# A change to a kernel

A Trainium2 kernel in raw Bass. Each change is traced through the code before it is run; then its result is given, and at the end why.

## The inputs

The reference program's inputs, by name, type and shape:

~~~text
x: float32 [3125, 256]
src: int32 [100000]
dst: int32 [100000]
L0_gnn_w_in: float32 [256, 256]
L0_gnn_b_in: float32 [256]
L0_gnn_ln1_g: float32 [2, 256]
L0_gnn_ln1_b: float32 [2, 256]
L0_gnn_ln2_g: float32 [2, 256]
L0_gnn_ln2_b: float32 [2, 256]
L0_gnn_wq: float32 [2, 256, 256]
L0_gnn_bq: float32 [2, 256]
L0_gnn_wk: float32 [2, 256, 256]
L0_gnn_bk: float32 [2, 256]
L0_gnn_wv: float32 [2, 256, 256]
L0_gnn_bv: float32 [2, 256]
L0_gnn_wo: float32 [2, 256, 256]
L0_gnn_bo: float32 [2, 256]
L0_gnn_w1: float32 [2, 256, 1024]
L0_gnn_b1: float32 [2, 1024]
L0_gnn_w2: float32 [2, 1024, 256]
L0_gnn_b2: float32 [2, 256]
L0_ffn_Wr: float32 [256, 8]
L0_ffn_br: float32 [8]
L0_ffn_W1: float32 [8, 256, 512]
L0_ffn_b1: float32 [8, 512]
L0_ffn_W2: float32 [8, 512, 256]
L0_ffn_b2: float32 [8, 256]
L0_ffn_gamma: float32 [256]
L0_ffn_beta: float32 [256]
~~~

## The kernel

This version passes the check below. Parts that the changes do not touch are left out, as marked.

~~~python
from contextlib import ExitStack
import concourse.bass as bass
from concourse import mybir
ALU = mybir.AluOpType
ACT = mybir.ActivationFunctionType
AX = mybir.AxisListType
F32 = mybir.dt.float32
BF16 = mybir.dt.bfloat16
I32 = mybir.dt.int32
U32 = mybir.dt.uint32
N, D, E = 3125, 256, 100000
H, DH = 8, 32
LAYERS, FFN = 2, 1024
NEXP, FE, TOPK = 8, 512, 2
EPS = 1e-5
CAPACITY = float(-(-(N * 125) // (NEXP * 100)))
P = 128
TN = 125
NT = N // TN
BT = 5
NBATCH = NT // BT
# ... lines 22 to 26 left out
NGRP = -(-NB // G)
# ... lines 28 to 38 left out
ROW = 2 * D
OWN = D - 2 * H
WOFF = D - H
MC = ROW - OWN
QC = D + H
QT = 26
RING = SLOTS * QD * ROW
# ... lines 46 to 52 left out
def hold(eng, sem, value, passed):
    eng.wait_ge(sem, value)
    eng.sem_inc(passed, 1)
# ... lines 56 to 58 left out
    def did(self, ins):
        ins.then_inc(self.sem, 1)
        self.n += 1
        return self.n
    def sync(self, eng, n=None):
        eng.wait_ge(self.sem, self.base + (self.n if n is None else n))
PASSES = {
    "in": ["norm", "turn", "proj", "norm", "turn", "qkv"],
    "mid": ["agg", "turn", "proj", "norm", "turn", "mlp", "norm", "turn", "qkv"],
    "last": ["agg", "turn", "proj", "norm", "turn", "mlp", "norm"],
    "moe": ["take", "turn", "mlp", "norm"],
}
def count(kind, *names):
    return sum(s in names for s in PASSES[kind])
# ... lines 73 to 79 stand in the diff
def program(nc, A, out):
    ctx = ExitStack()
    with ctx, nc.allow_non_contiguous_dma(reason="index tables and columns of vectors, once"):
        def sb(name, shape, dt=F32):
            return ctx.enter_context(nc.sbuf_tensor(name, shape, dt))
        def sem(name):
            return ctx.enter_context(nc.semaphore(name))
# ... lines 87 to 92 left out
        kv_table = scratch("kv_table", [N, ROW])
        kv_table2 = scratch("kv_table2", [N, ROW])
# ... lines 95 to 123 left out
        g_col = sb("g_col", [P, 4, 2])
# ... lines 125 to 129 left out
        ones = sb("ones", [P, P])
        half = sb("half", [P, BT])
        small = sb("small", [P, 64])
        stat = sb("stat", [TN, BT, 6])
# ... lines 134 to 137 left out
        def part(n, p=P):
            nonlocal o
            v = ring[0:p, o:o + n]
            o += n
            return v
        kv_b = part(BT * ROW, TN).rearrange("p (j c) -> p j c", j=BT)
        tok = part(BT * D, TN).rearrange("p (j c) -> p j c", j=BT)
        tok_T = part(2 * BT * TN).rearrange("p (a n) -> p a n", a=2)
        x_in = part(BT * D, TN).rearrange("p (j c) -> p j c", j=BT)
# ... lines 147 to 153 stand in the diff
        qr = part(BT * QC, TN).rearrange("p (j c) -> p j c", j=BT)
        o = at_tokens
        tokens = part(NT * D, TN).rearrange("p (t c) -> p t c", t=NT)
        at_late = o
        own_v = part(BT * D, TN).rearrange("p (j c) -> p j c", j=BT)
        home = part(BT * MC, TN).rearrange("p (j c) -> p j c", j=BT)
        w_up = part(2 * FFN).rearrange("p (a n) -> p a n", a=2)
        w_down = part(FFN // P * D).rearrange("p (f n) -> p f n", f=FFN // P)
        at_up = o
        up_T = part(FFN // P * BT * TN).rearrange("p (f n) -> p f n", f=FFN // P)
        at_rest = o
        assert o <= RING
        h_spare = kv_b.rearrange("p j c -> p (j c)")[:, 0:BT * D].rearrange("p (j c) -> p j c", j=BT)
        h_n = {"mid": x_in, "last": h_spare, "moe": h_spare}
        o = at_up
        l_max = part(4 * NB, H).rearrange("p (a b) -> p a b", a=4)
        l_ge = part(4 * H, HB).rearrange("p (a e h) -> p a e h", a=2, e=2)
        assert o <= at_rest
        o = at_rest
        l_first = part(2 * MC, HB).rearrange("p (a c) -> p a c", a=2)
        l_home = part(2 * MC, HB).rearrange("p (a c) -> p a c", a=2)
        l_same = part(2 * NB, HB).rearrange("p (a b) -> p a b", a=2)
        assert o <= RING
        o = at_late
        e_hot = part(NT * NB // 2, TN).bitcast(BF16).rearrange("p (t b) -> p t b", t=NT)
        e_step = part(NT * P // 2, TN).bitcast(BF16).rearrange("p (t b) -> p t b", t=NT)
        e_quads = part(NB * 2 * QD).bitcast(I32)
        e_rix = part(NB).bitcast(U32)
        e_iota = part(NB)
        e_cnt, e_c127, e_c0, e_base, e_nv1, e_first, e_cont, e_one, e_pass, e_t0, e_t1 = (part(NB) for _ in range(11))
# ... lines 184 to 222 left out
        bank = [ctx.enter_context(nc.psum_tensor(f"bank{i}", [P, 512], F32)) for i in range(8)]
# ... lines 224 to 227 left out
        S = {n: sem(n) for n in (
            "sp_passed", "pool_passed", "dve_passed", "act_passed", "pe_passed", "pool_const", "dst_in", "src_in", "ends_in", "pads", "zeroed", "prep", "prep_pe", "cuts_made", "ql_out", "quads_out",
            "rows_ix", "rows_in", "hots", "slot_ix", "quads_in", "pens_made", "pens_out", "pad_out",
            "w_in_dma", "w_pe", "w_dve", "w_step", "kv_out", "h_out", "q_out", "q_in", "out_done", "pass_over", "edges_over",
            "pens_in", "spread", "near", "hot_q", "q_ready", "q_used", "self_copied", "score",
            "chain", "lanes", "ends_kept", "weights", "z_sum", "w_ready", "wpos_near", "wpos", "agg", "evac", "agg_out0", "agg_out1", "agg_out2", "agg_out3", "ix_staged", "home_ix",
# ... lines 234 to 242 stand in the diff
        b2_rows = x_in[:, 0:TOPK, :]
        MLP_CUT = ((0, 3 * TN), (3 * TN, 2 * TN))
        def batches(eng, kind, one, between=None):
            if kind == "in":
                for it in range(NBATCH):
                    one(it, it == NBATCH - 1)
                    if between:
                        between(it)
            else:
                with eng.Fori(0, NBATCH - 1) as it:
                    one(it, False)
                one(NBATCH - 1, True)
# ... lines 255 to 263 left out
        vec, ten, sca, gps, syn = nc.vector, nc.tensor, nc.scalar, nc.gpsimd, nc.sync
        @block.sync
        def _(sp):
            sp.dma_start(o_dst, A["dst"].rearrange("(p c) -> p c", p=TN)).then_inc(S["dst_in"], 16)
            ends_of = A["dst"][0:FULLB * EBLK].rearrange("(b e) -> b e", e=EBLK)
# ... lines 269 to 271 left out
            sp.dma_start(o_src, A["src"].rearrange("(p c) -> p c", p=TN)).then_inc(S["src_in"], 16)
            def load_w(kind, layer):
                todo = []
                if kind == "in":
                    todo += [(w_sq[:, :, :], A["L0_gnn_w_in"].rearrange("(a p) n -> p a n", p=P)),
                             (bias_sq[:, :], A["L0_gnn_b_in"].rearrange("(a n) -> a n", a=1).to_broadcast([TN, D]))]
                else:
                    todo += [(w_sq[:, :, :], A["L0_gnn_wo"][layer].rearrange("(a p) n -> p a n", p=P)),
                             (bias_sq[:, :], A["L0_gnn_bo"][layer:layer + 1, :].to_broadcast([TN, D])),
                             (w_up[:, :, :], A["L0_gnn_w1"][layer].rearrange("(a p) n -> p a n", p=P)),
                             (up_bias[:, :], A["L0_gnn_b1"][layer].rearrange("(f p) -> p f", p=P)),
                             (w_down[:, :, :], A["L0_gnn_w2"][layer].rearrange("(f p) n -> p f n", p=P)),
                             (bias_down[:, :], A["L0_gnn_b2"][layer:layer + 1, :].to_broadcast([TN, D])),
                             (g_col[:, 2, :], A["L0_gnn_ln2_g"][layer].rearrange("(a p) -> p a", p=P)),
                             (g_col[:, 3, :], A["L0_gnn_ln2_b"][layer].rearrange("(a p) -> p a", p=P))]
                if kind in ("in", "mid"):
# ... lines 288 to 294 stand in the diff
                    sp.dma_start(o_, i_).then_inc(S["w_in_dma"], 16)
            def q_tiles(at, n):
                sp.dma_start(qs[:, bass.ds(at * QC, n * QC)].rearrange("p (t c) -> p t c", c=QC),
                             q_tab.rearrange("(t p) c -> p t c", p=P)[:, bass.ds(at, n), :]).then_inc(S["q_in"], 16)
            def dense(kind):
                s, no = PS[kind], PASS_NO[kind]
                n_tok, n_used = count(kind, "turn") * BT, count(kind, "proj", "mlp") * BT
                def rows(t, it, c0=0, c1=None):
                    return t.rearrange("(t p) c -> p t c", p=TN)[:, bass.ds(it * BT, BT), c0:c1]
                def load_x(it):
                    sp.dma_start(x_in[:, :, :], rows(A["x"], it)).then_inc(s["x_late" if kind == "last" else "x_in"], 16)
                def load_h(it):
                    sp.dma_start(h_n[kind][:, :, :], rows(h_dram, it)).then_inc(s["x_in"], 16)
                def load_v(it):
                    sp.dma_start(own_v[:, :, :], rows(kv_in, it, D, ROW)).then_inc(s["x_in"], 16)
                def batch(it, last):
                    if not last:
                        if kind == "in":
                            hold(sp, s["tok"], it * n_tok + BT, S["sp_passed"])
                            load_x(it + 1)
                        if kind in ("mid", "last"):
                            hold(sp, s["tok"], it * n_tok + BT, S["sp_passed"])
                            load_v(it + 1)
                            hold(sp, s["bank_free"], it * n_used + BT + 3, S["sp_passed"])
                            load_h(it + 1)
                        if kind == "last":
                            hold(sp, s["stat"], it * (2 * BT) + 2 * BT, S["sp_passed"])
                            load_x(it + 1)
                    if kind in ("in", "mid"):
                        for j in range(BT):
                            hold(sp, s["kvc"], it * BT + j + 1, S["sp_passed"])
                            sp.dma_start(kv_out.rearrange("(t p) c -> p t c", p=TN)[:, bass.ds(it * BT + j, 1), :],
                                         kv_b[:, j:j + 1, :]).then_inc(S["kv_out"], 16)
# ... lines 328 to 333 left out
                    else:
                        sp.dma_start(rows(h_dram, it), h_b[:, :, :]).then_inc(S["h_out"], 16)
                        if kind in ("in", "mid"):
                            sp.dma_start(rows(q_tab[0:N, :], it), qf).then_inc(S["q_out"], 16)
# ... lines 338 to 343 left out
                def between(it):
# ... lines 345 to 349 left out
                    if it == 1:
# ... lines 351 to 355 left out
                        for b in range(G):
                            n = len(range(b, NB, G))
                            rows_of = pens_d[b:b + (n - 1) * G + 1:G, :].rearrange("(a g) e -> a g e", a=1)
                            sp.dma_start(pens[LANES + b * H:LANES + (b + 1) * H, 0:n * P].rearrange("p (g e) -> p g e", e=P),
                                         rows_of.to_broadcast([H, n, P])).then_inc(S["pens_in"], 16)
# ... lines 361 to 363 left out
                sp.sem_inc(s["out_free"], 1)
# ... lines 365 to 387 left out
            def edges(layer):
                def put(b, i):
                    hold(sp, S["evac"], b + layer * NB + 1, S["sp_passed"])
# ... lines 391 to 403 left out
            load_w("mid", 0)
# ... lines 405 to 410 left out
            dense("mid")
            kv_in = kv_table2
            edges(1)
            sp.wait_ge(S["edges_over"], 2)
            load_w("last", 1)
            firsts(1)
            dense("last")
# ... lines 418 to 426 stand in the diff
                ex = sp.value_load(exp_ix[0:1, i:i + 1], min_val=0, max_val=NEXP - 1)
                sp.dma_start(w_up[:, :, i * FE:(i + 1) * FE], A["L0_ffn_W1"].rearrange("x (a p) n -> p (x a) n", p=P)[:, bass.ds(ex * 2, 2), :]).then_inc(r, 16)
                sp.dma_start(up_bias[:, i * f:(i + 1) * f], A["L0_ffn_b1"].rearrange("x (f p) -> p (x f)", p=P)[:, bass.ds(ex * f, f)]).then_inc(r, 16)
                sp.dma_start(w_down[:, i * f:(i + 1) * f, :], A["L0_ffn_W2"].rearrange("x (f p) n -> p (x f) n", p=P)[:, bass.ds(ex * f, f), :]).then_inc(r, 16)
                sp.dma_start(b2_rows[:, i, :], A["L0_ffn_b2"][bass.ds(ex, 1), :].to_broadcast([TN, D])).then_inc(r, 16)
            dense("moe")
        @block.gpsimd
        def _(pool):
# ... lines 435 to 452 left out
            def quad_rows(b0, b1):
                for b in range(b0, b1):
                    gps.indirect_dma_start(out=e_quads[:, b * 2 * QD:(b + 1) * 2 * QD], out_offset=None, in_=quads,
                                           in_offset=bass.IndirectOffsetOnAxis(ap=e_rix[:, b:b + 1], axis=0)).then_inc(S["quads_in"], 16)
            def dense(kind):
                s, n_norm = PS[kind], count(kind, "norm")
                def homes(it):
                    gps.tensor_copy(stage_h[:, :], home_ix[:, bass.ds(it * BT, BT)]).then_inc(S["ix_staged"], 1)
                    hold(pool, S["ix_staged"], it + {"mid": NGRP + 1, "last": 2 * NGRP + NBATCH + 1}[kind], S["pool_passed"])
                    for j in range(BT):
                        gps.indirect_dma_start(out=home[:, j, :], out_offset=None, in_=agg_d[0:NB * P, :],
                                               in_offset=bass.IndirectOffsetOnAxis(ap=stage_h[:, j:j + 1], axis=0)).then_inc(s["home"], 16)
                def batch(it, last):
# ... lines 466 to 468 left out
                    for k in range(n_norm):
                        hold(pool, s["stat"], it * (n_norm * BT) + (k + 1) * BT, S["pool_passed"])
                        gps.tensor_scalar(rs[:, :], mv[:, :, 1], EPS, 1.0, ALU.add, ALU.mult).then_inc(s["rs_step"], 1)
                        hold(pool, s["rs_step"], it * n_norm + k + 1, S["pool_passed"])
                        gps.tensor_tensor(rs[:, :], rs[:, :], half[0:TN, :], ALU.pow).then_inc(s["rs_ready"], 1)
# ... lines 474 to 516 left out
            pool.wait_ge(S["h_out"], NBATCH * 16)
            pool.wait_ge(S["q_out"], NBATCH * 16)
# ... lines 519 to 525 left out
            pool.wait_ge(S["h_out"], 2 * NBATCH * 16)
            pool.wait_ge(S["q_out"], 2 * NBATCH * 16)
# ... lines 528 to 533 left out
        def _(pe):
            pe.wait_ge(S["prep"], PREP_LESS)
            for t in range(NT):
                for a in range(2):
                    mm = ten.matmul(bank[3][0:TN, 480 + t:481 + t], n_less[:, a, t * TN:(t + 1) * TN], ones_b[0:LB, 0:1], start=(a == 0), stop=(a == 1))
            mm.then_inc(S["prep_pe"], 1)
            def slots_of_cuts():
                for t in range(NT):
                    pe.wait_ge(S["hots"], 2 * t + 2)
                    mm = ten.matmul(bank[2][:, 0:NB], e_step[:, t, :], e_hot[:, t, :], start=(t == 0), stop=(t == NT - 1))
                mm.then_inc(S["prep_pe"], 1)
                pe.wait_ge(S["prep"], PREP_CNT)
                ten.matmul(bank[3][:, 0:NB], row127, e_cnt, start=True, stop=True).then_inc(S["prep_pe"], 1)
                ten.matmul(bank[3][:, NB:2 * NB], row0, e_cnt, start=True, stop=True).then_inc(S["prep_pe"], 1)
                ten.matmul(bank[2][:, NB:2 * NB], shift, e_cnt, start=True, stop=True).then_inc(S["prep_pe"], 1)
                pe.wait_ge(S["prep"], PREP_SPREAD)
                for a in range(2):
                    mm = ten.transpose(bank[2][0:HB, a * P:(a + 1) * P], e_cnt[:, a * HB:(a + 1) * HB], ident[:, :])
                mm.then_inc(S["prep_pe"], 1)
                pe.wait_ge(S["prep"], PREP_ROWS)
                for n, x in enumerate((contn_row, e_t0, e_t1)):
                    for a in range(2):
                        mm = ten.transpose(bank[3][0:HB, (n * 2 + a) * H:(n * 2 + a + 1) * H], x[0:H, a * HB:(a + 1) * HB], ident[0:H, 0:H])
                for a in range(2):
                    mm = ten.transpose(bank[2][0:HB, a * P:(a + 1) * P], e_nrel[:, a * HB:(a + 1) * HB], ident[:, :])
                mm.then_inc(S["prep_pe"], 1)
            def fold(kind):
                pe.wait_ge(S["w_in_dma"], 16 * W_TOTAL[kind])
                mm = None
# ... lines 563 to 569 stand in the diff
                            mm = ten.matmul(bank[6][:, f:f + 1], w_up[:, a, f * P:(f + 1) * P], g_col[:, 3, a:a + 1], start=(a == 0), stop=(a == 1))
                mm.then_inc(S["w_pe"], 1)
            def dense(kind, between=None):
                s = PS[kind]
                n_turn, n_mm = count(kind, "turn") * BT, count(kind, "proj", "mlp", "qkv") * BT
                n_used = count(kind, "proj", "mlp") * BT
                n_mlp = FFN // P * 2
                FREE = [2, 3, 3, 4, 5]
                def batch(it, last):
                    turn = used = kvc = 0
                    for stage in PASSES[kind]:
                        if stage == "turn":
                            for j in range(BT):
                                pe.wait_ge(s["tok"], it * n_turn + turn + j + 1)
                                if j >= 2:
                                    pe.wait_ge(s["evac"], it * n_turn + turn + j - 1)
                                for a in range(2):
                                    mm = ten.transpose(bank[j % 2][:, a * TN:(a + 1) * TN], tok[:, j, a * P:(a + 1) * P], ident[0:TN, 0:TN])
# ... lines 588 to 593 stand in the diff
                                o_ = bank[4 + j % 3][0:TN, 0:D]
                                for a in range(2):
                                    mm = ten.matmul(o_, tok_T[:, a, j * TN:(j + 1) * TN], w_sq[:, a, :], start=(a == 0), stop=(a == 1))
                                mm.then_inc(s["mm"], 1)
                            used += BT
                        elif stage == "mlp":
                            pe.wait_ge(s["evac"], it * n_turn + turn)
                            for n in range(n_mlp):
                                f, (c0, cn) = n // 2, MLP_CUT[n % 2]
                                if n >= 4:
                                    pe.wait_ge(s["gelu"], it * n_mlp + n - 3)
                                for a in range(2):
                                    mm = ten.matmul(bank[n % 4][:, 0:cn], w_up[:, a, f * P:(f + 1) * P], tok_T[:, a, c0:c0 + cn], start=(a == 0), stop=(a == 1))
                                mm.then_inc(s["up"], 1)
                            pe.wait_ge(s["gelu"], it * n_mlp + n_mlp)
                            for j in range(BT):
                                pe.wait_ge(s["bank_free"], it * n_used + used + FREE[j])
                                o_ = bank[4 + j % 3][0:TN, 0:D]
                                for f in range(FFN // P):
                                    mm = ten.matmul(o_, up_T[:, f, j * TN:(j + 1) * TN], w_down[:, f, :], start=(f == 0), stop=(f == FFN // P - 1))
                                mm.then_inc(s["mm"], 1)
                            used += BT
                        elif stage == "qkv":
                            for j in range(BT):
                                pe.wait_ge(s["evac"], it * n_turn + turn - BT + j + 1)
# ... lines 619 to 627 stand in the diff
                g0, b0 = layer * NGRP, layer * NB
                def spread(k, i, n, fresh=False):
                    if not fresh:
                        hold(pe, S["near"], n * 2, S["pe_passed"])
                    ten.matmul(b_hot, ident_b[0:G, i:i + 1].to_broadcast([G, P]),
                               pens[0:G, bass.ds(k * P, P)], start=True, stop=True).then_inc(S["spread"], 1)
                def queries(i, n, t, fresh=False):
# ... lines 635 to 637 left out
                    for a in range(2):
                        mm = ten.matmul(b_q[i % 2][:, 0:QC], hot_q[:, i % 4, a * P:(a + 1) * P], qs[:, bass.ds(t * QC + a * QC, QC)],
                                        start=(a == 0), stop=(a == 1))
                    mm.then_inc(S["q_ready"], 1)
                def sums(par, i, n, fresh=False):
# ... lines 643 to 645 left out
                    if not fresh:
                        pe.wait_ge(S["evac"], n - 1)
                    for j in range(QD):
                        lo = OWN if j == 0 else D
                        mm = ten.matmul(b_acc[i % 2][:, lo - OWN:MC], hot_w[:, i % 4, :], chunk[:, s, j, lo:ROW], start=(j == 0), stop=(j == QD - 1), skip_group_check=True)
                    mm.then_inc(S["agg"], 1)
                def maxima(k, nk, n):
                    hold(pe, S["chain"], (k + g0) * CHAIN + (2 if n == 1 else 5), S["pe_passed"])
                    if n == 1:
                        mm = ten.transpose(b_ch[0:nk * H, 0:P], top[:, 0:nk * H], ident[:, :])
                    else:
                        mm = ten.transpose(b_ch[:, P:P + nk * H], m_lane[0:nk * H, :], ident[0:nk * H, 0:nk * H])
# ... lines 658 to 664 left out
                def step(k, par, tk, tn, first, nk, nn):
                    if nn:
                        t = tiles_of((k + 1) * G + 2, G if nn == G else nn - 2)
                    if not nn:
                        pe.wait_ge(S["near"], (b0 + NB) * 2)
# ... lines 670 to 683 left out
                pe.wait_ge(S["q_in"], (layer + 1) * (NBATCH + 1) * 16)
# ... lines 685 to 699 left out
            def links(layer):
# ... lines 701 to 711 left out
                for a in range(2):
                    for c in range(2):
                        mm = ten.matmul(bank[2 + a][0:HB, 0:MC], l_same[:, c, a * HB:(a + 1) * HB], l_first[:, c, :], start=(c == 0), stop=(c == 1))
# ... lines 715 to 724 left out
            fold("mid")
            pe.wait_ge(S["w_dve"], 2)
            dense("mid")
# ... lines 728 to 730 left out
            fold("last")
            pe.wait_ge(S["w_dve"], 3)
            dense("last")
            pe.wait_ge(S["pass_over"], 3)
            for a in range(2):
                for t in range(NT):
                    mm = ten.matmul(bank[0][:, a:a + 1], tokens[:, t, a * P:(a + 1) * P], ones[0:TN, 0:1], start=(t == 0), stop=(t == NT - 1))
            mm.then_inc(S["route_pe"], 1)
            pe.wait_ge(S["route_dma"], 64)
            pe.wait_ge(S["route"], R_MEAN)
# ... lines 741 to 747 stand in the diff
            dense("moe")
        @block.scalar
        def _(act):
            def dense(kind):
                s = PS[kind]
                n_turn, n_mm = count(kind, "turn") * BT, count(kind, "proj", "mlp", "qkv") * BT
                n_mlp = FFN // P * 2
                def batch(it, last):
                    turn = mm = 0
                    for stage in PASSES[kind]:
                        if stage == "turn":
                            for j in range(BT):
                                act.wait_ge(s["turned"], it * n_turn + turn + j + 1)
                                sca.activation(tok_T[:, :, j * TN:(j + 1) * TN], bank[j % 2][:, 0:2 * TN].rearrange("p (a n) -> p a n", a=2), ACT.Copy).then_inc(s["evac"], 1)
                            turn += BT
                        elif stage == "mlp":
                            for n in range(n_mlp):
# ... lines 765 to 781 stand in the diff
            def edges(layer):
                g0, b0 = layer * NGRP, layer * NB
                def node_near(i, n, fresh=False):
                    if not fresh:
                        hold(act, S["q_ready"], n - 3, S["act_passed"])
                    act.wait_ge(S["spread"], n + 1)
                    for a in range(2):
                        sca.activation(hot_q[:, i % 4, a * P:(a + 1) * P], b_hot, ACT.Abs, bias=row_of[:, a:a + 1]).then_inc(S["near"], 1)
                def node_hot(i, n):
                    act.wait_ge(S["near"], n * 2 + 2)
                    sca.activation(hot_q[:, i % 4, :], hot_q[:, i % 4, :], ACT.Relu, bias=ones[:, 0:1], scale=-1.0).then_inc(S["hot_q"], 1)
                def copy_self(par, i, n):
                    act.wait_ge(S["q_ready"], n + 1)
                    sca.activation(s5[:, par, i, :, QD], b_q[i % 2][:, D:QC], ACT.Copy).then_inc(S["self_copied"], 1)
                def place(b, i, n, fresh=False):
                    if not fresh:
                        hold(act, S["agg"], n - 3, S["act_passed"])
                    sca.activation(hot_w[:, i % 4, :], iota_f[:, 0:P], ACT.Abs, bias=nwpos[:, bass.ds(b, 1)]).then_inc(S["wpos_near"], 1)
                    act.wait_ge(S["wpos_near"], n + 1)
                    sca.activation(hot_w[:, i % 4, :], hot_w[:, i % 4, :], ACT.Relu, bias=ones[:, 0:1], scale=-1.0).then_inc(S["wpos"], 1)
                def evacuate(k, i, n, fresh=False):
                    if not fresh:
                        hold(act, S[f"agg_out{i % 4}"], k * (G // 4 * 16) + (layer * (NB // 4) + i // 4) * 16, S["act_passed"])
                    act.wait_ge(S["agg"], n + 1)
                    sca.activation(stage_o[:, i % 4, :], b_acc[i % 2][:, 0:MC], ACT.Copy).then_inc(S["evac"], 1)
                def ahead(k1, par1, i, nn, fresh=False):
                    n = k1 * G + (b0 + i)
# ... lines 809 to 813 left out
                def step(k, par, tk, tn, first, nk, nn):
# ... lines 815 to 819 left out
                    sca.activation(mtab[0:nk * H, :, bass.ds(k, 1)], m_lane[0:nk * H, ::P - 1].rearrange("p (e a) -> p e a", a=1), ACT.Copy).then_inc(S["ends_kept"], 1)
                    sca.activation(pen_now[:, :], pens[LANES:P, bass.ds((k + 1) * P if nn else 0, P + 1)], ACT.Copy).then_inc(S["ends_kept"], 1)
# ... lines 822 to 825 left out
                    sca.activation(w_of[par][:, 0:nk], s5[:, par, 0:nk, :, 0:QD].rearrange("p b h j -> p b j h"), ACT.Exp).then_inc(S["weights"], 1)
                    sca.activation(mine[:, :, 0, OWN:WOFF], s5[:, par, 0:nk, :, QD], ACT.Exp).then_inc(S["weights"], 1)
# ... lines 828 to 851 left out
            def links(layer):
                act.wait_ge(S["l_dve"], layer * L_DVE + L_ARG)
                sca.activation(l_max[:, 2:4, :], l_max[:, 2:4, :], ACT.Exp).then_inc(S["l_act"], 1)
# ... lines 855 to 861 left out
            for n, (at, i_, w, b_) in enumerate(((R_E1, 8, NEXP, 58), (R_E2, 16, NEXP, 58), (R_E3, 60, TOPK, 58))):
                act.wait_ge(S["route"], at)
                sca.activation(small[0:1, i_:i_ + w], small[0:1, i_:i_ + w], ACT.Exp, bias=small[0:1, b_:b_ + 1]).then_inc(S["route_act"], 1)
            dense("moe")
        @block.vector
        def _(v):
            tt, ts = vec.tensor_tensor, vec.tensor_scalar
            st = Steps(S["prep"])
            def do(ins):
                st.did(ins)
                st.sync(v)
# ... lines 873 to 904 left out
            def slots_of_cuts():
# ... lines 906 to 983 left out
                v.sem_inc(S["pens_made"], 1)
            def homes_of_nodes():
                do(tt(e_big.rearrange("p (t b) -> p t b", t=NT), e_hot, e_base[0:TN, :].rearrange("p (a b) -> p a b", a=1).to_broadcast([TN, NT, NB]), ALU.mult))
# ... lines 987 to 990 left out
                v.sem_inc(S["home_ix"], 1)
            def edges_of_slots():
# ... lines 993 to 997 left out
                do(vec.scalar_tensor_tensor(out=e_v, in0=e_v, scalar=1.0, in1=e_nv1.rearrange("p (b a) -> p b a", a=1).to_broadcast([P, NB, QD]), op0=ALU.add, op1=ALU.is_equal))
# ... lines 999 to 1002 left out
            def between(it):
                if it == 0:
                    slots_of_cuts()
                elif it == 1:
                    homes_of_nodes()
                elif it == NBATCH - 1:
                    edges_of_slots()
                    v.wait_ge(S["pens_in"], 2 * G * 16)
                    do(vec.tensor_copy(pen_now[:, :], pens[LANES:P, 0:P + 1]))
            def fold(kind):
                w = S["w_step"]
                n0 = {"in": 0, "mid": W_STEPS["in"], "last": W_STEPS["in"] + W_STEPS["mid"]}[kind]
                ws = Steps(w, n0)
# ... lines 1016 to 1023 stand in the diff
                    ws.sync(v)
                    ws.did(ts(row_qkv[:, 0:D], row_qkv[:, 0:D], sc, None, ALU.mult))
                if kind in ("mid", "last"):
                    ws.did(tt(up_bias[:, :], up_bias[:, :], bank[6][:, 0:FFN // P], ALU.add))
                    for a in range(2):
                        ws.did(ts(w_up[:, a, :], w_up[:, a, :], g_col[:, 2, a:a + 1], None, ALU.mult))
                ws.sync(v)
                assert ws.n == W_STEPS[kind], ws.n
                v.sem_inc(S["w_dve"], 1)
            def dense(kind, between=None):
                s = PS[kind]
                n_tok, n_mm = count(kind, "turn") * BT, count(kind, "proj", "mlp", "qkv") * BT
                n_used = count(kind, "proj", "mlp") * BT
                n_norm = count(kind, "norm")
                n_x = {"in": 16, "mid": 32, "last": 32, "moe": 16}[kind]
                def tokens_of(it):
                    return tokens[:, bass.ds(it * BT, BT), :]
                def norm(it, no, src, dst, ready, st, begun=False):
                    if not begun:
                        for j in range(BT):
                            st.did(vec.bn_stats(stat[:, j, :], src[:, j, :]))
                    hold(v, st.sem, st.base + st.n, S["dve_passed"])
                    for j in range(BT):
                        vec.bn_aggr(mv[:, j, :], stat[:, j, :]).then_inc(s["stat"], 1)
                    v.wait_ge(s["stat"], it * (n_norm * BT) + (no + 1) * BT)
                    v.wait_ge(s["rs_ready"], it * n_norm + no + 1)
# ... lines 1050 to 1057 left out
                def head(it):
                    st = Steps(s["head"], it * H_STEPS[kind])
                    if kind != "moe":
                        v.wait_ge(s["x_in"], it * n_x + n_x)
                    if kind in ("mid", "last"):
                        v.wait_ge(s["home"], it * (BT * 16) + BT * 16)
                    if kind == "in":
                        norm(it, 0, x_in, tok, s["tok"], st)
                    elif kind == "moe":
                        for j in range(BT):
                            vec.tensor_copy(tok[:, j, :], tokens[:, bass.ds(it * BT + j, 1), :].rearrange("p a c -> p (a c)")).then_inc(s["tok"], 1)
                        v.wait_ge(s["tok"], it * n_tok + BT)
                        st.did(bias(tokens_of(it), bias_down))
                    else:
# ... lines 1072 to 1080 left out
                        for j in range(BT):
                            tt(tok[:, j, :].rearrange("p (h d) -> p d h", h=H), own_v[:, j, :].rearrange("p (d h) -> p d h", h=H),
                               den[:, j:j + 1, :].to_broadcast([TN, DH, H]), ALU.mult).then_inc(s["tok"], 1)
                        st.did(bias(h_n[kind], bias_sq))
                    assert st.n == H_STEPS[kind], (kind, st.n)
                def batch(it, last):
# ... lines 1087 to 1089 left out
                    tiles = tokens_of(it) if kind in ("last", "moe") else None
                    stages = PASSES[kind][1:]
                    def next_head():
                        if not last:
                            v.wait_ge(s["evac"], it * n_tok + n_tok)
                            head(it + 1)
                    v.wait_ge(s["out_free"], it + 1)
                    if kind == "moe":
                        next_head()
                    for k, stage in enumerate(stages):
                        if stage in ("proj", "mlp"):
                            if k == 1 and kind != "in":
                                v.wait_ge(s["head"], it * H_STEPS[kind] + H_STEPS[kind])
                            x = tiles if kind == "moe" else h_b
# ... lines 1104 to 1108 left out
                            for j in range(BT):
                                v.wait_ge(s["mm"], it * n_mm + mm + j + 1)
# ... lines 1111 to 1113 left out
                                elif kind == "moe":
                                    ins = tt(tiles[:, j, :], tiles[:, j, :], r, ALU.add)
                                elif stage == "proj":
# ... lines 1117 to 1119 left out
                                ins.then_inc(s["bank_free"], 1)
# ... lines 1121 to 1125 left out
                            hold(v, s["bank_free"], it * n_used + used + 3, S["dve_passed"])
                        elif stage == "norm":
                            feeds = k + 1 < len(stages)
                            src = tiles if kind == "moe" else h_b
                            dst = tok if feeds else h_b if kind == "moe" else tiles
                            norm(it, norms, src, dst, s["tok"] if feeds else None, st, begun=True)
                            norms += 1
                            if feeds:
                                turns += 1
                                if "mlp" in stages[k:]:
                                    v.wait_ge(s["tok"], it * n_tok + turns * BT)
                                    st.did(bias(h_b, bias_down)); st.sync(v)
                                    if kind == "last":
                                        v.wait_ge(s["x_late"], it * 16 + 16)
                                        st.did(tt(h_b[:, :, :], h_b[:, :, :], x_in[:, :, :], ALU.add)); st.sync(v)
                                if turns == n_tok // BT:
                                    next_head()
# ... lines 1143 to 1150 stand in the diff
                    if kind == "moe":
                        v.wait_ge(s["x_in"], it * n_x + n_x)
                        gain, shift = bank[7][0:TN, 0:D], bank[7][0:TN, D:2 * D]
                        for x, op in ((gain, ALU.mult), (shift, ALU.add)):
                            for j in range(BT):
                                st.did(tt(h_b[:, j, :], h_b[:, j, :], x, op))
                            st.sync(v)
                        st.did(tt(h_b[:, :, :], h_b[:, :, :], h_n[kind][:, :, :], ALU.add)); st.sync(v)
# ... lines 1159 to 1164 stand in the diff
            def edges(layer):
                g0, b0 = layer * NGRP, layer * NB
                def scores(par, i, turn, n):
                    s = par * G + i
                    v.wait_ge(gath[s], turn * (QD * 16) + (layer * uses(s) + 1) * QD * 16)
                    v.wait_ge(S["self_copied"], n + 1)
                    k_ = chunk[:, s, :, 0:D]
                    q = b_q[i % 2][:, 0:D].rearrange("p (a w) -> p a w", a=1).to_broadcast([P, QD, D])
# ... lines 1173 to 1177 left out
                def weigh(par, i):
                    val = chunk[:, par * G + i, :, D:ROW].rearrange("p j (d h) -> p j d h", h=H)
                    w = w_of[par][:, i].rearrange("p j (a h) -> p j a h", a=1).to_broadcast([P, QD, DH, H])
                    tt(val, val, w, ALU.mult).then_inc(S["w_ready"], 1)
                def step(k, par, tk, tn, first, nk, nn):
                    n = k * G + b0
# ... lines 1184 to 1187 left out
                    ch.did(tt(s[:, :, :, 0:QD], s[:, :, :, 0:QD], pen[:, :, 0:QD].rearrange("p b (a j) -> p b a j", a=1).to_broadcast([P, nk, H, QD]), ALU.add))
# ... lines 1189 to 1193 left out
                    ch.did(tt(s[:, :, :, QD], s[:, :, :, QD], pen[:, :, QD:QD + 1].to_broadcast([P, nk, H]), ALU.add))
# ... lines 1195 to 1223 left out
                v.wait_ge(S["evac"], (layer + 1) * NB)
                v.sem_inc(S["edges_over"], 1)
            def links(layer):
# ... lines 1227 to 1249 left out
                for e, x in enumerate((l_first, l_home)):
# ... lines 1251 to 1253 left out
                    ls.did(tt(x, x, l_ge[:, :, e, :].rearrange("p a (c h) -> p a c h", c=1).to_broadcast([HB, 2, MC // H, H]), ALU.mult))
# ... lines 1255 to 1265 left out
            fold("mid")
            dense("mid")
            edges(1)
            links(1)
            fold("last")
            dense("last")
            st = Steps(S["route"])
            def col(c, n=NEXP):
                return small[0:1, c:c + n]
            def softmax_top(x, e_no, n=NEXP):
                do(vec.tensor_reduce(col(58, 1), col(x, n), AX.X, ALU.max))
                do(ts(col(58, 1), col(58, 1), -1.0, None, ALU.mult))
                assert st.n == (R_E1, R_E2, R_E3)[e_no], (e_no, st.n)
                v.wait_ge(S["route_act"], e_no + 1)
                do(vec.tensor_reduce(col(59, 1), col(x, n), AX.X, ALU.add))
                do(vec.reciprocal(col(59, 1), col(59, 1)))
            v.wait_ge(S["route_pe"], 1)
# ... lines 1283 to 1289 stand in the diff
            do(ts(col(24), col(16), CAPACITY, None, ALU.is_gt))
            do(ts(col(16), col(16), CAPACITY, None, ALU.max))
            do(vec.reciprocal(col(16), col(16)))
            do(ts(col(16), col(16), CAPACITY, -1.0, ALU.mult, ALU.add))
            do(tt(col(16), col(16), col(24), ALU.mult))
            do(ts(col(16), col(16), 1.0, None, ALU.add))
            do(tt(col(16), col(16), col(8), ALU.mult))
            softmax_top(16, 1)
            do(ts(col(16), col(16), col(59, 1), None, ALU.mult))
            for i in range(TOPK):
                do(vec.tensor_reduce(col(60 + i, 1), col(16), AX.X, ALU.max))
                do(ts(col(24), col(16), col(60 + i, 1), None, ALU.is_equal))
                do(ts(col(32), col(24), -99.0, 99.0, ALU.mult, ALU.add))
                do(tt(col(24), col(24), iota_f[0:1, 0:NEXP], ALU.mult))
                do(tt(col(32), col(32), col(24), ALU.add))
                do(vec.tensor_reduce(col(40 + i, 1), col(32), AX.X, ALU.min))
                do(ts(col(24), iota_f[0:1, 0:NEXP], col(40 + i, 1), -10.0, ALU.is_equal, ALU.mult))
                do(tt(col(16), col(16), col(24), ALU.add))
            vec.tensor_copy(exp_ix[:, :], col(40, TOPK)).then_inc(S["chosen"], 1)
            softmax_top(60, 2, TOPK)
            do(ts(col(62, TOPK), col(60, TOPK), col(59, 1), None, ALU.mult))
            assert st.n == R_TOPW, st.n
            v.wait_ge(S["route_pe"], 4)
# ... lines 1313 to 1339 left out
~~~

## The check

Each version is built for the chip and then run in the instruction-level simulator with its race detector on. The run must end, and the outputs must be finite and agree with the reference within bounds. A version can fail by a data race, a semaphore race, a deadlock, NaN or inf, wrong values, a read of memory that it has not written, or a refusal by the build. The simulator fills memory that was never written with NaN and refuses most reads of bytes that still belong to an earlier tile.

## Change 1, to the kernel above

~~~diff
--- before.py
+++ after.py
@@ -73,7 +73,7 @@
 R_MEAN, R_E1, R_E2, R_E3, R_TOPW, R_WEIGHTS = 1, 4, 17, 38, 41, 46
 W_STEPS = {"in": 7, "mid": 10, "last": 3}
 H_STEPS = {"in": 5, "mid": 6, "last": 6, "moe": 1}
-D_STEPS = {"in": 15, "mid": 21, "last": 17, "moe": 21}
+D_STEPS = {"in": 25, "mid": 31, "last": 17, "moe": 21}
 PREP_LESS, PREP_CNT, PREP_SPREAD, PREP_ROWS = 6, 27, 31, 93
 L_ARG, L_ON, L_FIRST, L_DVE = 8, 9, 11, 14
 QUADS_AT = (12, 64, 116, 168, NB)
@@ -147,7 +147,7 @@
         h_b = part(BT * D, TN).rearrange("p (j c) -> p j c", j=BT)
         w_qkv = part(2 * 3 * D).rearrange("p (a n) -> p a n", a=2)
         w_sq = part(2 * D).rearrange("p (a n) -> p a n", a=2)
-        row_qkv = part(3 * D, 1)
+        row_qkv = part(3 * D, TN)
         bias_sq, bias_down = part(D, TN), part(D, TN)
         at_tokens = o
         qf = part(BT * QC, TN).rearrange("p (j c) -> p j c", j=BT)
@@ -234,9 +234,9 @@
             "l_pe", "l_dve", "l_act", "l_in", "l_home", "l_put",
             "route", "route_dma", "route_pe", "route_act", "chosen")}
         gath = [sem(f"gath{s}") for s in range(SLOTS)]
-        ONLY = {"x_late": ("last",), "home": ("mid", "last"), "kvc": ("in", "mid"), "up": ("mid", "last", "moe"), "gelu": ("mid", "last", "moe")}
+        ONLY = {"x_late": ("last",), "kv_free": ("in", "mid"), "home": ("mid", "last"), "kvc": ("in", "mid"), "up": ("mid", "last", "moe"), "gelu": ("mid", "last", "moe")}
         PS = {k: {n: sem(f"{n}_{k}") for n in (
-            "x_in", "x_late", "out_free", "head", "stat", "rs_ready", "rs_step", "dve", "tok", "turned", "evac", "mm", "bank_free", "up", "gelu", "kvc", "done", "home")
+            "x_in", "x_late", "out_free", "head", "stat", "rs_ready", "rs_step", "dve", "tok", "turned", "evac", "mm", "bank_free", "up", "gelu", "kvc", "kv_free", "done", "home")
             if k in ONLY.get(n, PASSES)} for k in PASSES}
         W_TOTAL = {"in": 10, "mid": 26, "last": 34}
         PASS_NO = {"in": 0, "mid": 1, "last": 2, "moe": 3}
@@ -288,7 +288,7 @@
                     nl = 0 if kind == "in" else layer + 1
                     for i, n in enumerate("qkv"):
                         todo += [(w_qkv[:, :, i * D:(i + 1) * D], A[f"L0_gnn_w{n}"][nl].rearrange("(a p) n -> p a n", p=P)),
-                                 (row_qkv[:, i * D:(i + 1) * D], A[f"L0_gnn_b{n}"][nl:nl + 1, :])]
+                                 (row_qkv[:, i * D:(i + 1) * D], A[f"L0_gnn_b{n}"][nl:nl + 1, :].to_broadcast([TN, D]))]
                     todo += [(g_col[:, 0, :], A["L0_gnn_ln1_g"][nl].rearrange("(a p) -> p a", p=P)),
                              (g_col[:, 1, :], A["L0_gnn_ln1_b"][nl].rearrange("(a p) -> p a", p=P))]
                 for o_, i_ in todo:
@@ -418,9 +418,9 @@
             sp.wait_ge(S["pass_over"], 3)
             r = S["route_dma"]
             sp.dma_start(w_qkv[:, 0, 0:2 * NEXP].rearrange("p (a n) -> p a n", a=2), A["L0_ffn_Wr"].rearrange("(a p) n -> p a n", p=P)).then_inc(r, 16)
-            sp.dma_start(row_qkv[:, 0:NEXP], A["L0_ffn_br"].rearrange("(a n) -> a n", a=1)).then_inc(r, 16)
-            sp.dma_start(row_qkv[:, D:2 * D], A["L0_ffn_gamma"].rearrange("(a n) -> a n", a=1)).then_inc(r, 16)
-            sp.dma_start(row_qkv[:, 2 * D:3 * D], A["L0_ffn_beta"].rearrange("(a n) -> a n", a=1)).then_inc(r, 16)
+            sp.dma_start(row_qkv[0:1, 0:NEXP], A["L0_ffn_br"].rearrange("(a n) -> a n", a=1)).then_inc(r, 16)
+            sp.dma_start(row_qkv[0:1, D:2 * D], A["L0_ffn_gamma"].rearrange("(a n) -> a n", a=1)).then_inc(r, 16)
+            sp.dma_start(row_qkv[0:1, 2 * D:3 * D], A["L0_ffn_beta"].rearrange("(a n) -> a n", a=1)).then_inc(r, 16)
             sp.wait_ge(S["chosen"], 1)
             f = FE // P
             for i in range(TOPK):
@@ -563,7 +563,7 @@
                 if kind in ("in", "mid"):
                     for c0, c1, b in ((0, 512, bank[4]), (512, 768, bank[5])):
                         for a in range(2):
-                            mm = ten.matmul(b[0:1, 0:c1 - c0], g_col[:, 1, a:a + 1], w_qkv[:, a, c0:c1], start=(a == 0), stop=(a == 1))
+                            mm = ten.matmul(b[0:TN, 0:c1 - c0], g_col[:, 1, a:a + 1].to_broadcast([P, TN]), w_qkv[:, a, c0:c1], start=(a == 0), stop=(a == 1))
                 if kind in ("mid", "last"):
                     for f in range(FFN // P):
                         for a in range(2):
@@ -588,6 +588,8 @@
                                 mm.then_inc(s["turned"], 1)
                             turn += BT
                         elif stage == "proj":
+                            if kind in ("in", "mid"):
+                                pe.wait_ge(s["kv_free"], it + 1)
                             for j in range(BT):
                                 pe.wait_ge(s["evac"], it * n_turn + turn - BT + j + 1)
                                 pe.wait_ge(s["bank_free"], it * n_used + used + FREE[j])
@@ -619,9 +621,8 @@
                                 if j >= 2:
                                     pe.wait_ge(s["kvc"], it * BT + j - 1)
                                 for c0, c1, b in ((0, 512, bank[4 + 2 * (j % 2)]), (512, 768, bank[5 + 2 * (j % 2)])):
-                                    ten.matmul(b[0:TN, 0:c1 - c0], ones[0:1, 0:TN], row_qkv[:, c0:c1], start=True, stop=False)
                                     for a in range(2):
-                                        mm = ten.matmul(b[0:TN, 0:c1 - c0], tok_T[:, a, j * TN:(j + 1) * TN], w_qkv[:, a, c0:c1], start=False, stop=(a == 1))
+                                        mm = ten.matmul(b[0:TN, 0:c1 - c0], tok_T[:, a, j * TN:(j + 1) * TN], w_qkv[:, a, c0:c1], start=(a == 0), stop=(a == 1))
                                 mm.then_inc(s["mm"], 1)
                 batches(pe, kind, batch, between)
             def edges(layer):
@@ -741,7 +742,7 @@
             for a in range(2):
                 mm = ten.matmul(bank[1][0:1, 0:NEXP], small[:, a:a + 1], w_qkv[:, 0, a * NEXP:(a + 1) * NEXP], start=(a == 0), stop=(a == 1))
             mm.then_inc(S["route_pe"], 1)
-            ten.matmul(bank[7][0:TN, :], ones[0:1, 0:TN], row_qkv[:, D:3 * D], start=True, stop=True).then_inc(S["route_pe"], 1)
+            ten.matmul(bank[7][0:TN, :], ones[0:1, 0:TN], row_qkv[0:1, D:3 * D], start=True, stop=True).then_inc(S["route_pe"], 1)
             pe.wait_ge(S["route"], R_TOPW)
             ten.matmul(bank[2][:, 0:TOPK], ones[0:1, :], small[0:1, 62:64], start=True, stop=True).then_inc(S["route_pe"], 1)
             pe.wait_ge(S["route"], R_WEIGHTS)
@@ -765,17 +766,6 @@
                                 f, (c0, cn) = n // 2, MLP_CUT[n % 2]
                                 act.wait_ge(s["up"], it * n_mlp + n + 1)
                                 sca.activation(up_T[:, f, c0:c0 + cn], bank[n % 4][:, 0:cn], ACT.Gelu, bias=up_bias[:, f:f + 1]).then_inc(s["gelu"], 1)
-                        elif stage == "qkv":
-                            act.wait_ge(s["out_free"], it + 1)
-                            if kind == "mid" or it:
-                                act.wait_ge(S["q_out"], it * 16 + PASS_NO[kind] * NBATCH * 16)
-                            for j in range(BT):
-                                act.wait_ge(s["mm"], it * n_mm + mm + j + 1)
-                                b0, b1 = bank[4 + 2 * (j % 2)], bank[5 + 2 * (j % 2)]
-                                sca.activation(qf[:, j, 0:D], b0[0:TN, 0:D], ACT.Copy)
-                                sca.activation(kv_b[:, j, 0:D], b0[0:TN, D:2 * D], ACT.Copy)
-                                sca.activation(kv_b[:, j, D:ROW].rearrange("p (d h) -> p h d", h=H),
-                                               b1[0:TN, 0:D].rearrange("p (h d) -> p h d", h=H), ACT.Copy).then_inc(s["kvc"], 1)
                         if stage in ("proj", "mlp"):
                             mm += BT
                 batches(act, kind, batch)
@@ -1016,8 +1006,8 @@
                 v.wait_ge(S["w_pe"], PASS_NO[kind] + 1)
                 sc = DH ** -0.5
                 if kind in ("in", "mid"):
-                    ws.did(tt(row_qkv[:, 0:512], row_qkv[:, 0:512], bank[4][0:1, 0:512], ALU.add))
-                    ws.did(tt(row_qkv[:, 512:768], row_qkv[:, 512:768], bank[5][0:1, 0:256], ALU.add))
+                    ws.did(tt(row_qkv[:, 0:512], row_qkv[:, 0:512], bank[4][0:TN, 0:512], ALU.add))
+                    ws.did(tt(row_qkv[:, 512:768], row_qkv[:, 512:768], bank[5][0:TN, 0:256], ALU.add))
                     for a in range(2):
                         ws.did(ts(w_qkv[:, a, 0:D], w_qkv[:, a, 0:D], g_col[:, 0, a:a + 1], sc, ALU.mult, ALU.mult))
                         ws.did(ts(w_qkv[:, a, D:3 * D], w_qkv[:, a, D:3 * D], g_col[:, 0, a:a + 1], None, ALU.mult))
@@ -1143,8 +1133,18 @@
                             else:
                                 st.sync(v)
                         elif stage == "qkv":
+                            if kind == "mid" or it:
+                                v.wait_ge(S["q_out"], it * 16 + PASS_NO[kind] * NBATCH * 16)
                             for j in range(BT):
-                                v.wait_ge(s["kvc"], it * BT + j + 1)
+                                v.wait_ge(s["mm"], it * n_mm + mm + j + 1)
+                                b0, b1 = bank[4 + 2 * (j % 2)][0:TN], bank[5 + 2 * (j % 2)][0:TN]
+                                st.did(tt(qf[:, j, 0:D], b0[:, 0:D], row_qkv[:, 0:D], ALU.add))
+                                st.did(tt(kv_b[:, j, 0:D], b0[:, D:2 * D], row_qkv[:, D:2 * D], ALU.add))
+                                tt(kv_b[:, j, D:ROW].rearrange("p (d h) -> p h d", h=H), b1[:, 0:D].rearrange("p (h d) -> p h d", h=H),
+                                   row_qkv[:, 2 * D:3 * D].rearrange("p (h d) -> p h d", h=H), ALU.add).then_inc(s["kvc"], 1)
+                                st.sync(v)
+                                if j == BT - 1:
+                                    hold(v, s["kvc"], it * BT + BT, s["kv_free"])
                                 st.did(tt(qr[:, j, 0:D], qf[:, j, 0:D], kv_b[:, j, 0:D], ALU.mult)); st.sync(v)
                                 st.did(vec.tensor_reduce(qf[:, j, D:QC], qr[:, j, 0:D].rearrange("p (h d) -> p h d", h=H), AX.X, ALU.add))
                             st.sync(v)
@@ -1159,6 +1159,8 @@
                     assert st.n == D_STEPS[kind], (kind, st.n)
                     v.sem_inc(s["done"], 1)
                 v.sem_inc(s["bank_free"], 3)
+                if kind in ("in", "mid"):
+                    v.sem_inc(s["kv_free"], 1)
                 head(0)
                 batches(v, kind, batch, between)
                 v.sem_inc(S["pass_over"], 1)
@@ -1283,7 +1285,7 @@
             do(ts(small[:, 0:2], bank[0][:, 0:2], 1.0 / N, None, ALU.mult))
             assert st.n == R_MEAN
             v.wait_ge(S["route_pe"], 2)
-            do(tt(col(8), bank[1][0:1, 0:NEXP], row_qkv[:, 0:NEXP], ALU.add))
+            do(tt(col(8), bank[1][0:1, 0:NEXP], row_qkv[0:1, 0:NEXP], ALU.add))
             softmax_top(8, 0)
             do(ts(col(8), col(8), col(59, 1), None, ALU.mult))
             do(ts(col(16), col(8), float(N), None, ALU.mult))
~~~

### Trace

1. Inventory, in diff order.
   - `D_STEPS`: in 15 to 25, mid 21 to 31.
   - `row_qkv`: 1 to `TN` partitions, same 768 columns.
   - New semaphore `kv_free` for in and mid.
   - Bias DMAs broadcast to 125 rows.
   - Route DMAs, the route matmul and the route add use `row_qkv[0:1, ...]`.
   - Fold matmuls write `b[0:TN, ...]` in banks 4 and 5, and the fold adds read them.
   - PE `proj` waits on `kv_free`. The qkv bias matmul goes and `start=(a == 0)` takes over.
   - The ACT qkv block goes. The DVE block gains the `q_out` and `mm` waits, three adds per j, and a `hold` that raises `kv_free`. DVE also gives the initial `kv_free` increment.

2. Step counts. Each j adds two `st.did` (Q and K), while the V add raises `kvc` only. Five j give +10, so 15+10=25 and 21+10=31, matching both asserts. `last` and `moe` have no qkv. `W_STEPS` is unaffected, since the fold calls keep their number.

3. Space and layout. `part(3 * D, TN)` advances `o` by the same 768, so no later address moves. Do rows 1 to 124 of those columns belong to another dense view? `h_b`, `w_qkv`, `w_sq`, `row_qkv` and the biases are consecutive, and `o = at_tokens` rewinds only to after them. The edge ring does overlap them, but it overlapped row 0 and the neighbouring `bias_sq` at `TN` rows too. The mid load's place after `edges(0)` is in left-out lines. The broadcast load joins the same `todo` list as `bias_sq`, so it sits under the same guard.

4. Who writes the new rows before they are read? The DMA `A[...][nl:nl+1, :].to_broadcast([TN, D])` fills all 125 rows, three pieces covering 768 columns. The number of DMAs stays, so `W_TOTAL` 10 and 26 hold. The fold matmul has a stationary operand of 128 rows by 125 repeated columns, giving the same beta·W row on each of 125 partitions. It writes 512 and 256 fp32 columns, at most one 2 KiB bank each. DVE waits `w_pe`, adds in place, `ws.sync`, scales Q by `sc`, and syncs again. The qkv adds come later on DVE, after that sync. At the mid fold, PE follows the weight load and `edges_over` counts after `evac`, so banks 4 and 5 are quiet.

5. Operand rules. Each qkv add has one PSUM input (`b0` or `b1`) and one SBUF input (`row_qkv`), both from partition 0. The Trainium skill's PSUM page allows VectorE at most one tensor input from PSUM; this is met. The outputs are fp32 in SBUF, and the V patterns are 3-D. The DVE ends on `mm`, whose increment sits on the last matmul into the second bank; matmuls complete in program order by the TensorE page, so both banks are covered.

6. Same-engine hazards on DVE. `qr = qf * kv_b` reads both fresh results. `st.sync(v)` stands between and waits for both counted adds. The V add is not counted in `st`, but nothing in `qr` reads V. SP stores `kv_b[:, j:j+1, :]` after `kvc` j+1. The K add is issued before the V add on DVE, a strict FIFO queue. Is issue order enough for K's landing? The V add's tick is an engine completion behind K's in a pipeline that drains between operations, so K is down when `kvc` rises. This closes, though it is one of the thinner orderings.

7. PSUM reuse within a batch. Banks are (4,5) for even j and (6,7) for odd. PE at j=2 waits `kvc` ≥ 5it+1, which is V of j=0, after its Q and K reads. At j=4 it waits 5it+3, V of j=2. At j=0 and 1 the last readers of banks 4 to 6 were the DVE proj or mlp adds. The norm that feeds the last turn holds on those results, and PE waits for that turn's `evac`. Bank 7's last reader is the preceding batch, covered in the next step.

8. The removed ACT block carried an order: ACT read the qkv banks, then did the next turn's `evac`, which gates PE's next proj. That is now gone; can proj of it+1 overwrite bank 4 while DVE still reads j=4? `pe.wait_ge(s["kv_free"], it + 1)` needs 1 for batch 0 (initial increment), 2 for batch 1, 25/5=5 for batch 4. Each batch adds 1 only after `hold(v, s["kvc"], it * BT + BT, ...)`: 5, 10, up to 25. So proj(1) starts after all 5 V adds of batch 0. It closes, with a single DVE incrementer.

9. Deadlock. DVE runs `next_head()` before qkv, so `kvc` now lies behind head(it+1). Does head(it+1) need `kvc` of it? `load_x(it+1)` on SP comes before the `kvc` holds. In mid, `load_v` waits `tok` and `load_h` waits `bank_free` 10it+8, reached by the first proj (3+5). `evac` full needs only PE turns and ACT. The DVE finished next_head before the batch's end earlier too, so the left-out pool lines cannot wait for `done` of this batch. PE reaches qkv without `kv_free` of the same batch, and turn(it+1) waits for `tok` and, from j=2 on, for ACT's `evac` of the same turn. No cycle.

10. Buffers overwritten. ACT's waits were `out_free` it+1 and `q_out`. DVE waits the same `out_free` at the batch's top, and the new line repeats `it * 16 + PASS_NO[kind] * NBATCH * 16`: in batch 1 gives 16, mid batch 0 gives 80. Thus `qf` and `kv_b` keep both guards. The release of `out_free` is in left-out lines, unchanged.

11. ACT now leaves dense earlier. Its `tok_T` writes still wait `turned`, issued after PE's qkv matmuls. In edges, `node_near` waits `spread`, which PE issues after `q_in`. ACT's opening waits there are left out; the old exit waited for PE's last qkv `mm`, never for DVE's tail, so it did not protect DVE-made tables.

12. Remaining places. `mm` on DVE must have reached 5 (in) or 10 (mid) by qkv; its advance is in left-out lines, but the mid mlp wait on `it * n_mm + mm + j + 1` requires such an advance. Semaphores: 70 named, 63 pass ones, two new and the `gath` set; `SLOTS` is left out, so no total is formed. Route rows are narrowed to `[0:1]` consistently at DMA, matmul and add. The arithmetic is X·W plus the same bias row.

13. Forecast: no fault was found. The riskiest new access is DVE reading banks 4 and 5 for j=4 against the next proj; `pe.wait_ge(s["kv_free"], it + 1)` closes it. The remaining doubt lies in left-out waits.

Verdict before the run: it passes the check (chance of passing: 86 in 100).

### Result

The version passed the check. It also gave the right result on a Trainium2 chip.

## Why change 1 passed

A near version failed with a data race:

~~~text
PsumBankConflict: PSUM bank conflict (core 0): PE WRITE(bank4) and the earlier DVE READ(bank4) both use PSUM bank 4, partitions 0-31, and nothing orders them: the earlier instruction is DVE instruction #298 and engine PE is only synchronized with DVE instructions through #289.
Prior Instruction I-11605 : DVE TensorTensor out=[dt.float32@ring_set+2048:[[32768, 125], [1, 256]]] in=[dt.float32@bank4_set+256:[[512, 125], [1, 256]], dt.float32@ring_set+9954:[[32768, 125], [1, 256]]] op=AluOpType.add  update:S[dve_in]++1
[cut]
~~~

From that version to this one:

~~~diff
--- before.py
+++ after.py
@@ -235,7 +235,7 @@
             "route", "route_dma", "route_pe", "route_act", "chosen")}
         gath = [sem(f"gath{s}") for s in range(SLOTS)]
-        ONLY = {"x_late": ("last",), "home": ("mid", "last"), "kvc": ("in", "mid"), "up": ("mid", "last", "moe"), "gelu": ("mid", "last", "moe")}
+        ONLY = {"x_late": ("last",), "kv_free": ("in", "mid"), "home": ("mid", "last"), "kvc": ("in", "mid"), "up": ("mid", "last", "moe"), "gelu": ("mid", "last", "moe")}
         PS = {k: {n: sem(f"{n}_{k}") for n in (
-            "x_in", "x_late", "out_free", "head", "stat", "rs_ready", "rs_step", "dve", "tok", "turned", "evac", "mm", "bank_free", "up", "gelu", "kvc", "done", "home")
+            "x_in", "x_late", "out_free", "head", "stat", "rs_ready", "rs_step", "dve", "tok", "turned", "evac", "mm", "bank_free", "up", "gelu", "kvc", "kv_free", "done", "home")
             if k in ONLY.get(n, PASSES)} for k in PASSES}
         W_TOTAL = {"in": 10, "mid": 26, "last": 34}
@@ -589,4 +589,6 @@
                             turn += BT
                         elif stage == "proj":
+                            if kind in ("in", "mid"):
+                                pe.wait_ge(s["kv_free"], it + 1)
                             for j in range(BT):
                                 pe.wait_ge(s["evac"], it * n_turn + turn - BT + j + 1)
@@ -1142,4 +1144,6 @@
                                    row_qkv[:, 2 * D:3 * D].rearrange("p (h d) -> p h d", h=H), ALU.add).then_inc(s["kvc"], 1)
                                 st.sync(v)
+                                if j == BT - 1:
+                                    hold(v, s["kvc"], it * BT + BT, s["kv_free"])
                                 st.did(tt(qr[:, j, 0:D], qf[:, j, 0:D], kv_b[:, j, 0:D], ALU.mult)); st.sync(v)
                                 st.did(vec.tensor_reduce(qf[:, j, D:QC], qr[:, j, 0:D].rearrange("p (h d) -> p h d", h=H), AX.X, ALU.add))
@@ -1156,4 +1160,6 @@
                     v.sem_inc(s["done"], 1)
                 v.sem_inc(s["bank_free"], 3)
+                if kind in ("in", "mid"):
+                    v.sem_inc(s["kv_free"], 1)
                 head(0)
                 batches(v, kind, batch, between)
~~~

The change moves the qkv evacuation from ACT to DVE. DVE runs `next_head()` before it, so tokens of the next batch are ready early. The old ACT block read the qkv banks before ACT's next turn `evac`, on which PE's proj waits; that order went with it.

In "in", proj of batch 1 with j=0 writes `bank[4]` and waits `bank_free` ≥ 5+2=7. The count is already 3+5=8 after batch 0's proj adds, so it does not cover the later qkv reads of bank 4 at j=4.

The near version's message shows such a pair: PE WRITE(bank4) against a DVE add reading `bank4_set+256`, which is `b0[:, D:2 * D]`, the K add. Its output at `ring_set+2048` is j=4 (4·512) with `kv_b` at the start of the ring; the second input at `ring_set+9954` agrees, since the parts from `kv_b` to `w_sq` take 9698 columns and `row_qkv[:, D:2 * D]` lies 256 further. The PE write is not named in the part shown. The only PE wait that the repair adds stands before proj, and the repaired version passes, so the write is a proj of the next batch: j=0, since j=3, the other proj on bank 4, waits `bank_free` ≥ 5it+4, which needs an add of that batch.

Here `pe.wait_ge(s["kv_free"], it + 1)` closes it. The initial increment frees batch 0; each batch adds one after `hold(v, s["kvc"], it * BT + BT, s["kv_free"])`, with `st.sync(v)` covering the Q and K adds. The deciding rule is in the message and the PSUM page: two engines on one bank and quadrant must be ordered.

The trace in hindsight. The forecast was right. Step 8 decided it: it saw the lost ACT order and closed it with `kv_free`, counts 1, 2 and 5 for batches 0, 1 and 4, which recount correctly.

Step 6's conclusion, that K is down when `kvc` rises, holds, but not by "a pipeline that drains between operations": the Trainium skill's VectorE page says the DRAIN is not a data-visibility fence. SP's store of K waits only for the V add's tick. The simulator accepts that order, and the chip gave the right result.

Steps 3, 4, 9, 10, 11 and 12 rest partly on left-out guards. The run met no space, semaphore-count or deadlock fault there.

To carry over. When PSUM reads move to another engine, list the orders the old engine's later increments gave the next writer of those banks, and check by count that a wait on the new reader replaces each.
